# A change to a kernel

A Trainium2 kernel in raw Bass. Each change is traced through the code before it is run; then its result is given, and at the end why.

## The inputs

From the reference program:

~~~python
kernel_name = 'mk_decoder_postln_d1_seqx_r4_000eb5'
~~~

The reference program's inputs, by name, type and shape:

~~~text
x: float32 [1, 2048, 256]
ctx_1024: float32 [1, 1601, 256]
L0_attn_Wq: float32 [256, 512]
L0_attn_Wk: float32 [256, 512]
L0_attn_Wv: float32 [256, 512]
L0_attn_Wo: float32 [512, 256]
L0_attn_bo: float32 [256]
L0_xattn_Wq: float32 [256, 256]
L0_xattn_bq: float32 [256]
L0_xattn_Wk: float32 [256, 256]
L0_xattn_bk: float32 [256]
L0_xattn_Wv: float32 [256, 256]
L0_xattn_bv: float32 [256]
L0_xattn_Wo: float32 [256, 256]
L0_xattn_bo: float32 [256]
L0_ffn_gate_w: float32 [16, 256]
L0_ffn_w1: float32 [16, 128, 256]
L0_ffn_w3: float32 [16, 128, 256]
L0_ffn_w2: float32 [16, 256, 128]
L0_ffn_sw1: float32 [128, 256]
L0_ffn_sw3: float32 [128, 256]
L0_ffn_sw2: float32 [256, 128]
~~~

## The kernel

This version passes the check below. Parts that the changes do not touch are left out, as marked.

~~~python
from contextlib import ExitStack
import concourse.bass as bass
from concourse import mybir
F32 = mybir.dt.float32
BF16 = mybir.dt.bfloat16
F32R = mybir.dt.float32r
I32 = mybir.dt.int32
U32 = mybir.dt.uint32
ALU = mybir.AluOpType
ACT = mybir.ActivationFunctionType
X = mybir.AxisListType.X
XY = mybir.AxisListType.XY
P = 128
SEQ, DIM = 2048, 256
KEYS = 1601
TILES = SEQ // P
CHUNK = 512
CHUNKS = SEQ // CHUNK
TPC = CHUNK // P
DK = DIM // P
S_HEADS, S_DH = 8, 64
S_HID = S_HEADS * S_DH
SF = S_HID // P
S_SCALE = S_DH ** -0.5
C_HEADS, C_DH = 16, 16
C_SCALE = C_DH ** -0.5
GROUP = 4
GROUPS = C_HEADS // GROUP
KT = -(-KEYS // P)
LASTK = KEYS - (KT - 1) * P
VW = P // GROUP
SPLIT = 3
LEVELS = 2
SROWS = SPLIT * C_DH
# ... lines 35 to 37 left out
SIDES = 2
HALF = P // SIDES
PAIRS = GROUP // SIDES
MAIN = KEYS // CHUNK
REST = -(-(KEYS - MAIN * CHUNK) // 2) * 2
PIECES = MAIN + 1
# ... lines 44 to 51 stand in the diff
MOVE_DEN_AT = 7
DEN = CHUNK * GROUP // P
EXPERTS, HID, TOPK = 16, 128, 4
FFN = EXPERTS + 1
W_PARTS = DK + 1
GATE_FIRST = (CHUNKS - 1) * TPC
EPS = 1e-5
BATCHES = 2
TOKEN_TILES = (GATE_FIRST, TILES - GATE_FIRST)
FIRST_TOKEN = (0, GATE_FIRST)
# ... lines 62 to 66 left out
STAGE_BATCH = (0, 0, 0, 1)
# ... lines 68 to 70 left out
STAGE_HALF = tuple(n // 2 for n in STAGE_TILES)
# ... lines 72 to 88 left out
def krows(kt):
    return P if kt < KT - 1 else LASTK
# ... lines 91 to 95 left out
def decoder_layer(nc, a, out):
    with ExitStack() as ctx:
        def sb(name, shape, dt=F32):
            return ctx.enter_context(nc.sbuf_tensor(name, shape, dt))
        def sem(name):
            return ctx.enter_context(nc.semaphore(name))
# ... lines 102 to 111 left out
        def bank(n, w=1):
            return psum[:, n * CHUNK:(n + w) * CHUNK]
        NUM_BANK = 3
        x_rows = sb("x_rows", [P, TILES, ROW])
        x_sb = x_rows[:, :, 0:DIM]
# ... lines 117 to 119 left out
        ident = sb("ident", [P, P])
        half_neg = sb("half_neg", [P, TPC])
        stats = sb("stats", [P, TPC, 6])
        meanvar = sb("meanvar", [P, TPC, 2])
        var_eps = sb("var_eps", [P, TPC])
        rstd = sb("rstd", [P, TPC])
        bq_c = sb("bq_c", [P, DK])
# ... lines 127 to 133 left out
        bo_row, bv_row, boc_row = rows[:, 0, :], rows[:, 1, :], rows[:, 2, :]
# ... lines 135 to 145 left out
        before = sb("before", [P, P], F32R)
# ... lines 147 to 152 left out
        KW, VALS = C_HEADS // SIDES * KEYS, KT * C_HEADS * VW
        region1 = as_written.enter_context(nc.sbuf_tensor("region1", [P, KW + VALS], F32))
        ekT = region1[:, 0:SF * SEQ].rearrange("p (f n) -> p f n", f=SF)
        xk = region1[:, SF * SEQ:SF * SEQ + DK * S_HID].rearrange("p (k n) -> p k n", k=DK)
        vals = region1[:, KW:KW + VALS].rearrange("p (g t h w) -> p g t h w", g=GROUPS, t=KT, h=GROUP)
        region2 = as_written.enter_context(nc.sbuf_tensor("region2", [P, (3 * GROUP + 4 * PAIRS) * CHUNK], F32))
        def r2(at, n):
            return region2[:, at:at + n]
        ek = r2(0, TILES * CHUNK).rearrange("p (t n) -> p t n", t=TILES)
# ... lines 162 to 171 stand in the diff
        as_written.close()
        for_experts = ExitStack()
        w_all = for_experts.enter_context(
            nc.sbuf_tensor("w_all", [P, (EXPERTS + W_GAP) * W_PARTS, DIM], F32))
        sums = for_experts.enter_context(nc.sbuf_tensor("sums", [P, TILES, DIM], F32))
        given = for_experts.enter_context(nc.sbuf_tensor("given", [P, G_SLOTS, TOPK, DIM], F32))
        for_experts.close()
        kstack = sb("kstack", [P, C_HEADS // SIDES, KEYS], F32R)
        sb("place_of_vals_and_prob", [P, VALS + 3 * GROUP * CHUNK])
        qstack = sb("qstack", [P, 4, PAIRS, CHUNK], F32R)
        in_attention = ExitStack()
        xT = in_attention.enter_context(nc.sbuf_tensor("xT", [P, DK, SEQ], F32))
        region3 = in_attention.enter_context(nc.sbuf_tensor("region3", [P, R3], F32))
        def r3(at, n):
            return region3[:, at:at + n]
        wq_s, wk_s, wv_s = (r3(1024 * n, 1024).rearrange("p (k n) -> p k n", k=DK) for n in range(3))
        wo_s = r3(3072, 1024).rearrange("p (f n) -> p f n", f=SF)
        fold = r3(4096, 1024).rearrange("p (f n) -> p f n", f=SF)
# ... lines 190 to 195 stand in the diff
        den_c = sb("den_c", [P, DK, CHUNK])
        x2T = sb("x2T", [P, DK, CHUNK])
        w_shared = sb("w_shared", [P, W_PARTS, DIM])
        x_in = sb("x_in", [P, X_SLOTS, ROW])
        xT_in = sb("xT_in", [P, 3, DIM])
# ... lines 201 to 204 left out
        y_out = sb("y_out", [P, Y_SLOTS, DIM])
# ... lines 206 to 220 left out
        kc_ready, kc_copied, k_split, k_written, k_stacked, vc_ready, vc_copied, vals_ready, ones_written = sems(
            "kc_ready", "kc_copied", "k_split", "k_written", "k_stacked", "vc_ready", "vc_copied", "vals_ready",
            "ones_written")
        zeros_written, k_cleared, q_cleared = sems("zeros_written", "k_cleared", "q_cleared")
        (q_ready, q_centred, q_exp, qn_ready, qT_ready, qT_copied, y_ready, y_read, b_var, b_rstd,
         x1_ready, x1T_ready, x1T_copied, qp_ready, qf_copied, q_split, q_written) = sems(
# ... lines 227 to 229 left out
        q_stacked = sems(*(f"q_stacked{g}" for g in range(GROUPS)))
# ... lines 231 to 238 left out
        cleared_rows, sorted_cleared, x1_biased = sems("cleared_rows", "sorted_cleared", "x1_biased")
# ... lines 240 to 258 left out
        CHUNK_STEPS = GROUPS * KT
# ... lines 260 to 263 left out
        for c in range(CHUNKS - 1):
            first = CHUNK_STEPS * (c + 1)
# ... lines 266 to 277 left out
        for step in range(STEPS):
            STEP_SLOT.append(STEP_SLOT[-1] + GROUP + (step in EXTRA))
        def slot(s, j):
            return STEP_SLOT[s] + j
        LAST_GROUP = KT * (CHUNKS * GROUPS - 1)
        WIDE_FROM = STEP_SLOT[LAST_GROUP]
        WIDE_RING = tuple((WIDE_FROM + k) % 3 for k in range(3)) + (4, 5, 6, 7)
        assert units_until(LAST_GROUP - 3) == CHUNKS * GROUPS * UNITS
# ... lines 286 to 288 left out
            return bank(WIDE_RING[(n - WIDE_FROM) % len(WIDE_RING)])
        def emptied(s, j):
            return slot(s, j) + 1
        def extra_slot(what, arg):
# ... lines 293 to 299 stand in the diff
        for i in range(-AHEAD, len(WORK) + BEHIND):
            if i in LAST:
                IN_TURN.append(LAST[i])
            if i + AHEAD < len(WORK):
# ... lines 304 to 311 left out
        SCATTER_AT = {37 + 2 * k: divmod(k, TPC) for k in range(TOPK * TPC)}
        SORT_AT = {}
        for stage, first, pace in ((0, 114, 2), (1, 166, 1.5), (2, 196, 0.75)):
# ... lines 315 to 334 left out
        def _(sp):
            for n in range(CHUNKS):
                sp.dma_start(xT[:, :, n * CHUNK:(n + 1) * CHUNK],
                             a["xT"][:, n * CHUNK:(n + 1) * CHUNK].rearrange("(k p) n -> p k n", p=P)).then_inc(ld_xT[n], 16)
            sp.dma_start(ctxT, a["ctxT"].rearrange("(k p) n -> p k n", p=P)).then_inc(ld_ctx, 16)
            sp.dma_start(wk_c, a["L0_xattn_Wk"].rearrange("(k p) n -> p k n", p=P)).then_inc(ld_ctx, 16)
            sp.dma_start(x_sb[:, :, :], a["x"].rearrange("(t p) n -> p t n", p=P)).then_inc(ld_x, 16)
# ... lines 342 to 345 left out
            for row, name in ((bo_row, "L0_attn_bo"), (bv_row, "L0_xattn_bv"), (boc_row, "L0_xattn_bo")):
                sp.dma_start(row[:, :], a[name].rearrange("(a n) -> a n", a=1).broadcast_to([P, DIM])).then_inc(ld_bias, 16)
            sp.dma_start(bq_c[:, :], a["bq2"]).then_inc(ld_bias, 16)
# ... lines 349 to 357 left out
            for side in range(SIDES):
                sp.dma_start(kstack[HALF * side + SROWS:HALF * side + MROW, :, :].bitcast(F32).rearrange("r h n -> r (h n)"),
                             zeros_d.rearrange("(o a) b -> o (a b)", o=1)[:, 0:KW].broadcast_to([MROW - SROWS, KW])
                             ).then_inc(k_cleared, 16)
                row = HALF * side + MROW
                sp.dma_start(kstack[row:row + 1, :, :].bitcast(F32).rearrange("o h n -> o (h n)"),
                             ones_d.rearrange("(o a) b -> o (a b)", o=1)[:, 0:KW]).then_inc(k_stacked, 16)
            for f in range(DK):
                sp.wait_ge(k_split, f + 1)
                for k in range(LEVELS):
                    sp.dma_start(kparts_d[k, f * P:(f + 1) * P, :], kpart[:, k, f].bitcast(F32)).then_inc(k_written, 16)
# ... lines 369 to 398 left out
            def stack_max(G):
                sp.wait_ge(neg_ready, G + 1)
                if G >= 2:
                    sp.wait_ge(max_stacked, 16 * SIDES * (G - 1))
                sp.dma_start(max_d[G % 2].rearrange("w (a q) -> a w q", q=VW), negT[:, G % 2, :]).then_inc(max_written, 16)
                sp.wait_ge(max_written, 16 * (G + 1))
                for side in range(SIDES):
                    row = HALF * side + MROW
                    sp.dma_start(
                        qstack[row:row + 1, buffer(G), :, :].bitcast(F32).rearrange("o p n -> o (p n)"),
                        max_d[G % 2].rearrange("(o s w) n -> o s (w n)", o=2, s=SIDES)[0:1, side]).then_inc(max_stacked, 16)
            def move_num(G):
                c, g = divmod(G, GROUPS)
                k, first = divmod(g * GROUP * C_DH, P)
# ... lines 413 to 419 left out
                for h in range(GROUP):
                    sp.dma_start(num_c[first + C_DH * h:first + C_DH * (h + 1), k, :],
                                 numT[VW * h:VW * h + C_DH, :]).then_inc(num_moved, 16)
            def move_den(G):
                k, first = divmod(G % GROUPS * GROUP * C_DH, P)
# ... lines 425 to 433 left out
            for c in range(CHUNKS):
                sp.wait_ge(q_split, c + 1)
                sp.dma_start(qparts_d[:, :, c * CHUNK:(c + 1) * CHUNK].rearrange("k (f p) n -> p (k f) n", p=P),
                             qpart.bitcast(F32).rearrange("p k (f n) -> p (k f) n", f=DK)).then_inc(q_written, 16)
                if c == 0:
                    sp.wait_ge(q_written, 16)
# ... lines 440 to 456 left out
            def load_tile(i):
                kind, v = WORK[i]
                if kind == "expert":
                    b = int(v >= FIRST_SLOT[1])
                    if v in FIRST_SLOT:
                        for stage in range(STAGES):
                            if STAGE_BATCH[stage] == b:
                                for half in range(2):
                                    sp.wait_ge(scattered[stage][half], 16 * TOPK * STAGE_HALF[stage])
# ... lines 466 to 477 left out
                at = (t - FIRST_TOKEN[b]) * P * TOPK
                sp.dma_start(given[:, t % G_SLOTS, :, :],
                             given_d[b][at:at + P * TOPK, :].rearrange("(p j) n -> p j n", j=TOPK)
                             ).then_inc(ld_given[t % G_SLOTS], 16)
# ... lines 482 to 489 stand in the diff
                    stack_queries(G + 3)
                if kt == MOVE_NUM_AT and G >= 1:
                    move_num(G - 1)
                if kt == MOVE_DEN_AT and G >= 1:
                    move_den(G - 1)
                if kt == STACK_MAX_AT and G + 1 < CHUNKS * GROUPS:
                    stack_max(G + 1)
# ... lines 497 to 500 left out
                if s == KT + 6:
# ... lines 502 to 505 left out
                if s in LOADS_AT:
                    e = LOADS_AT[s]
                    if e < BELOW:
                        sp.wait_ge(ring_full, emptied(KT * G - 1, GROUP - 1))
                    else:
                        sp.wait_ge(pv_done, KT * (CHUNKS * GROUPS - 2))
# ... lines 512 to 530 left out
        def _(pool):
            k = [0]
            def link(ins):
                k[0] += 1
                ins.then_inc(pool_step, 1)
                pool.wait_ge(pool_step, k[0])
            pool.memset(context, 0.0).then_inc(zeros_ready, 1)
# ... lines 538 to 561 left out
            pool.memset(region1[:, KW:KW + VALS].rearrange("p (n w) -> p n w", w=VW)[:, :, C_DH:VW], 1.0).then_inc(zeros_ready, 1)
            for t in range(TILES):
                pool.tensor_tensor(x_sb[:, t, :], x_sb[:, t, :], bo_row[:, :], ALU.add).then_inc(x_biased, 1)
            def inverse_deviation(var, done, t, w):
                pool.wait_ge(var, t + 1)
                at = t % TPC if w == 1 else 0
                pool.tensor_tensor(rstd[:, at:at + w], var_eps[:, at:at + w], half_neg[:, 0:w],
                                   ALU.pow).then_inc(done, 1)
            def mark(stage, half, j):
                n = STAGE_HALF[stage]
                at = STAGE_FIRST[stage] + half * n
                first = at - FIRST_TOKEN[STAGE_BATCH[stage]]
                if j >= 1:
                    pool.wait_ge(scattered[stage][half], 16 * j * n)
# ... lines 576 to 578 left out
            def scatter(stage, half, t, j):
                pool.indirect_dma_start(out=sorted_d[STAGE_BATCH[stage]][:, :],
                                        out_offset=bass.IndirectOffsetOnAxis(ap=slots[:, t, j:j + 1], axis=0),
                                        in_=x_rows[:, t, :], in_offset=None).then_inc(scattered[stage][half], 16)
            def sort_row(stage, j, t):
                half, first = divmod(t, STAGE_HALF[stage])
# ... lines 585 to 587 left out
                if first == 0:
                    mark(stage, half, j)
                scatter(stage, half, STAGE_FIRST[stage] + t, j)
            def give(i):
                kind, v = WORK[i]
                if kind == "expert":
                    pool.wait_ge(y_copied, v + 1)
                    pool.indirect_dma_start(
                        out=given_d[int(v >= FIRST_SLOT[1])][:, :],
                        out_offset=bass.IndirectOffsetOnAxis(
                            ap=x_in[:, v % X_SLOTS, DIM:DIM + 1].bitcast(I32), axis=0),
                        in_=y_out[:, v % Y_SLOTS, :], in_offset=None).then_inc(y_stored[v % Y_SLOTS], 16)
            def inverse_variance(t):
# ... lines 601 to 619 stand in the diff
                      base=TOKEN_TILES[0] * P * TOPK, channel_multiplier=1).then_inc(cleared_rows, 2)
            def divide(c, k):
                pool.wait_ge(den_moved, 16 * (GROUPS * c + GROUPS // DK * (k + 1)))
                pool.wait_ge(num_moved, 16 * GROUP * (GROUPS * c + GROUPS // DK * (k + 1)))
                if c >= 1 and k == 0:
                    pool.wait_ge(ring_full, extra_slot("proj", (c - 1, TPC - 1)) + 1)
                pool.tensor_tensor(attnT[:, k, :], num_c[:, k, :], den_c[:, k, :], ALU.mult).then_inc(attn_ready, 1)
            def add_attention(c, t):
                at = TPC * c + t
                pool.wait_ge(ring_read, extra_slot("proj", (c, t)) + 1)
                pool.tensor_tensor(x_sb[:, at, :], proj[:, t, :], x_sb[:, at, :], ALU.add).then_inc(co_read, 1)
            def normalise(c):
                pool.wait_ge(c_rstd, c + 1)
                for t in range(TPC):
                    at = TPC * c + t
                    pool.tensor_scalar(x_sb[:, at, :], x_sb[:, at, :], meanvar[:, t, 0:1], rstd[:, t:t + 1],
                                       ALU.subtract, ALU.mult).then_inc(x2_ready, 1)
# ... lines 637 to 667 left out
            t, half = TILES - 1, TOPK // 2
# ... lines 669 to 674 left out
            pool.tensor_tensor(sums[:, t, :], mine[:, 0, :], sums[:, t, :], ALU.add).then_inc(last_combined, 1)
# ... lines 676 to 678 left out
        def _(act):
            act.dma_start(wk_s, a["L0_attn_Wk"].rearrange("(k p) n -> p k n", p=P)).then_inc(ld_wk, 16)
            for f in range(SF):
                act.wait_ge(kmax_ready, f + 1)
                act.activation(ekT[:, f, :], bank(4 * (f % 2), 4), ACT.Exp, bias=nkmax[:, f:f + 1],
                               accum_out=ksum[:, f:f + 1]).then_inc(k_exp, 1)
            for t in range(TILES):
                act.wait_ge(ekT_ready, t + 1)
                act.activation(ek[:, t, :], bank(4 + t % 2), ACT.Copy).then_inc(ek_copied, 1)
            act.wait_ge(xk_ready, 1)
# ... lines 689 to 729 stand in the diff
                    act.wait_ge(den_in, 16 * G)
                    act.wait_ge(num_moved, 16 * GROUP * G)
                act.activation(numT[:, :], bank(NUM_BANK), ACT.Copy).then_inc(num_copied, 1)
            def copy_proj(c, t, n):
# ... lines 734 to 736 left out
                act.activation(proj[:, t, :], ring(n)[:, 0:DIM], ACT.Copy).then_inc(ring_read, 1)
            def copy_x2T(c, k, n):
# ... lines 739 to 741 left out
                act.activation(x2T[:, k, :], ring(n), ACT.Copy).then_inc(ring_read, 1)
            def copy_logits(c, half, n):
                act.wait_ge(ring_full, n + 1)
                at = TPC * c + 2 * half
                act.activation(logits[:, at:at + 2, :].rearrange("p t e -> p (t e)"),
                               ring(n)[:, 0:2 * EXPERTS], ACT.Copy).then_inc(ring_read, 1)
            def copy_rank(stage, n):
# ... lines 749 to 752 left out
                act.activation(rank[:, 0:w, :].rearrange("p t e -> p (t e)"),
                               ring(n)[:, 0:w * EXPERTS], ACT.Copy).then_inc(ring_read, 1)
# ... lines 755 to 758 left out
            def last_x2T(k):
                act.wait_ge(x2T_ready, k + 1)
                act.activation(x2T[:, k, :], turn_bank("x2T", k), ACT.Copy).then_inc(x2T_copied, 1)
            def last_logits():
                act.wait_ge(logits_ready, 1)
                act.activation(logits[:, GATE_FIRST:TILES, :].rearrange("p t e -> p (t e)"),
                               turn_bank("logits", 0)[:, 0:TPC * EXPERTS], ACT.Copy).then_inc(logits_copied, 1)
            def last_rank():
                act.wait_ge(rank_ready, 1)
                act.wait_ge(slots_ready, STAGES - 1)
                act.activation(rank[:, 0:TPC + 1, :].rearrange("p t e -> p (t e)"),
                               turn_bank("rank", 0)[:, 0:(TPC + 1) * EXPERTS], ACT.Copy).then_inc(rank_copied, 1)
            def copy_rows(i):
# ... lines 772 to 774 left out
                act.activation(xT_in[:, i % 3, :], turn_bank("tile", i)[:, 0:DIM], ACT.Copy).then_inc(xT_copied, 1)
# ... lines 776 to 780 left out
            def copy_act(i):
# ... lines 782 to 784 left out
                act.activation(actT[:, i % 2, :], bank(i % 2)[:, 0:P], ACT.Copy).then_inc(actT_copied, 1)
            def take_out(i):
                kind, v = WORK[i]
                if kind == "expert":
                    act.wait_ge(y_done, i + 1)
                    if v >= Y_SLOTS:
# ... lines 791 to 801 stand in the diff
                    if j == (2 if s >= LAST_GROUP else 1):
                        if kt == 1 and G >= 1:
                            copy_num(G - 1)
# ... lines 805 to 808 left out
                n = slot(s, GROUP)
                if what == "proj":
                    copy_proj(*arg, n)
                elif what == "x2T":
                    copy_x2T(*arg, n)
                elif what == "logits":
# ... lines 815 to 839 left out
        def _(pe):
# ... lines 841 to 885 left out
            for f in range(SF):
# ... lines 887 to 891 left out
            cross_keys(1, 3)
            pe.wait_ge(ctx_copied, 2)
            for j in range(SF):
# ... lines 895 to 900 stand in the diff
            def max_unit(u):
                G, p, qt, n = unit(u)
                g = G % GROUPS
# ... lines 904 to 911 stand in the diff
                for at, t in enumerate(tiles):
                    for side in range(SIDES):
                        rows_of = slice(HALF * side, HALF * side + MROW)
                        mm = pe.matmul(bank(unit_bank(u) + side)[:, at * w:(at + 1) * w],
# ... lines 916 to 988 stand in the diff
                    pe.wait_ge(ring_read, n - len(WIDE_RING) + 1)
                elif k >= 3:
                    pe.wait_ge(max_read, CHUNKS * GROUPS * UNITS)
                elif n >= 3:
                    pe.wait_ge(ring_read, n - 2)
            def scores(s, j):
                G, kt = divmod(s, KT)
                g, r = G % GROUPS, krows(kt)
                n = slot(s, j)
                if kt == 0 and j == 0:
                    pe.wait_ge(max_stacked, 16 * SIDES * (G + 1))
                ring_free(n)
                p, side = divmod(j, SIDES)
# ... lines 1002 to 1004 left out
            def weigh(s, half):
# ... lines 1006 to 1008 left out
                if half == 0:
                    pe.wait_ge(ring_read, emptied(s, GROUP - 1))
# ... lines 1011 to 1017 left out
            def weigh_whole(s):
                G, kt = divmod(s, KT)
                g, r = G % GROUPS, krows(kt)
                pe.wait_ge(ring_read, emptied(s, GROUP - 1))
# ... lines 1022 to 1143 left out
            def turn_act(i):
# ... lines 1145 to 1147 left out
                pe.transpose(bank(i % 2)[:, 0:P], act_h[:, i % 2, :], ident[:, :]).then_inc(actT_ready, 1)
            def outer(i):
# ... lines 1150 to 1156 left out
                pe.matmul(bank(2 + i % 2)[:, 0:DIM], actT[:, i % 2, :], part_of(kind, v, DK),
                          start=True, stop=True).then_inc(y_done, 1)
            def behind_scores(s):
                what, arg = EXTRA.get(s, (None, None))
                n = slot(s, GROUP)
                if what == "proj":
                    out_proj(*arg, n)
                elif what == "x2T":
                    turn_x2(*arg, n)
                elif what == "logits":
                    gate_logits(*arg, n)
                elif what == "rank":
                    ring_free(n)
# ... lines 1170 to 1177 stand in the diff
                    weigh(s - 2, 0)
                for u in units[0:1]:
                    max_unit(u)
                scores(s, 0)
# ... lines 1182 to 1184 left out
                for u in units[1:]:
                    max_unit(u)
# ... lines 1187 to 1199 left out
            pe.wait_ge(max_read, CHUNKS * GROUPS * UNITS)
            for i in range(-AHEAD, len(WORK) + BEHIND):
# ... lines 1202 to 1220 left out
                if i == 2:
                    pe.wait_ge(num_copied, CHUNKS * GROUPS)
# ... lines 1223 to 1225 left out
        def _(dve):
            n = [0]
            def link(ins):
                n[0] += 1
                ins.then_inc(vec_step, 1)
                dve.wait_ge(vec_step, n[0])
            dve.memset(attnT[:, 0, :], 0.0).then_inc(idle_ready, 1)
            for f in range(SF):
                dve.wait_ge(kT_ready, f + 1)
                dve.tensor_reduce(nkmax[:, f:f + 1], bank(4 * (f % 2), 4), X, ALU.max, negate=True).then_inc(kmax_ready, 1)
            dve.wait_ge(k_exp, SF)
            link(dve.reciprocal(krec[:, :], ksum[:, :]))
            dve.wait_ge(ctx_ready, 1)
            dve.wait_ge(zeros_ready, 1)
            for half in (0, S_DH):
                dve.tensor_copy(context[half:half + S_DH, :, half:half + S_DH],
                                bank(4)[half:half + S_DH, :].rearrange("p (f n) -> p f n", f=SF)
                                [:, :, half:half + S_DH]).then_inc(ctx_copied, 1)
            dve.wait_ge(fold_ready, 1)
            for j in range(SF):
# ... lines 1246 to 1257 stand in the diff
            qmax = [small[:, 32 * b:32 * b + S_HEADS] for b in range(2)]
            qsum = [small[:, 32 * b + 8:32 * b + 8 + S_HEADS] for b in range(2)]
            qrec = [small[:, 32 * b + 16:32 * b + 16 + S_HEADS] for b in range(2)]
            def heads(ap):
                return ap.rearrange("p (h d) -> p h d", h=S_HEADS)
            def spread(ap):
                return ap.rearrange("p (h o) -> p h o", o=1).broadcast_to([P, S_HEADS, S_DH])
            def read_max(u):
                G, p, qt, n = unit(u)
                dve.wait_ge(max_scores, u + 1)
                both = bank(unit_bank(u), SIDES).rearrange("p (b n) -> p b n", b=SIDES)
                if qt is None:
                    dve.tensor_reduce(mpart[:, G % 2, :, :, p, n].rearrange("p t b -> p b t"),
                                      both[:, :, 0:TPC * REST].rearrange("p b (t n) -> p b t n", t=TPC),
# ... lines 1272 to 1296 stand in the diff
                        dve.wait_ge(q_centred, i - 1)
                        dve.wait_ge(qn_ready, i - 1)
# ... lines 1299 to 1323 stand in the diff
                                       mpart[:, G % 2].rearrange("p t s h n -> p t (s h) n"), X, ALU.max, negate=True))
                if G >= 2:
                    dve.wait_ge(max_written, 16 * (G - 1))
                dve.transpose(negT[:, G % 2, :], negmax[:, G % 2, :]).then_inc(neg_ready, 1)
            def invert(G):
                dve.wait_ge(den_in, 16 * (G + 1))
                dve.reciprocal(den[:, G % 2, :], den[:, G % 2, :]).then_inc(den_ready, 1)
            def divide_last():
                k = DK - 1
                dve.wait_ge(den_moved, 16 * CHUNKS * GROUPS)
                dve.wait_ge(num_moved, 16 * GROUP * CHUNKS * GROUPS)
                dve.tensor_tensor(attnT[:, k, :], num_c[:, k, :], den_c[:, k, :], ALU.mult).then_inc(last_attn_ready, 1)
            def add_attention(c, t):
# ... lines 1337 to 1343 left out
                dve.tensor_tensor(x_sb[:, at, :], change, x_sb[:, at, :], ALU.add).then_inc(co_read, 1)
# ... lines 1345 to 1348 left out
            def normalise(c, rsig, done):
                dve.wait_ge(rsig, c + 1)
                for t in range(TPC):
                    dve.tensor_scalar(x_sb[:, TPC * c + t, :], x_sb[:, TPC * c + t, :], meanvar[:, t, 0:1],
                                      rstd[:, t:t + 1], ALU.subtract, ALU.mult).then_inc(done, 1)
            def add_eps(sig):
                dve.tensor_scalar(var_eps[:, :], meanvar[:, :, 1], EPS, None, ALU.add).then_inc(sig, 1)
            def wide(ap, n):
                return ap.rearrange("p (t o) -> p t o", o=1).broadcast_to([P, n, EXPERTS])
            def gate_centre(c):
# ... lines 1359 to 1366 left out
                dve.tensor_tensor(work, logits[:, lo:hi, :], wide(one, n), ALU.subtract).then_inc(gate_centred, 1)
# ... lines 1368 to 1375 left out
            def gate_top(c):
                for t in range(TPC * c, TPC * (c + 1)):
                    ins = dve.max(top8[:, t, :], probs[:, t, :])
                link(ins)
            def gate_which(c):
                for t in range(TPC * c, TPC * (c + 1)):
                    ins = dve.max_index(which8[:, t, :], top8[:, t, :], probs[:, t, :])
# ... lines 1383 to 1474 left out
            def tile_owners(b):
                n = SLOT_TILES[b]
                first, other = who[:, 0, 0:n], who[:, 1, 0:n]
# ... lines 1478 to 1505 left out
            def combine(t):
                n = t % G_SLOTS
                half = TOPK // 2
# ... lines 1509 to 1675 left out
~~~

## The check

Each version is built for the chip and then run in the instruction-level simulator with its race detector on. The run must end, and the outputs must be finite and agree with the reference within bounds. A version can fail by a data race, a semaphore race, a deadlock, NaN or inf, wrong values, a read of memory that it has not written, or a refusal by the build. The simulator fills memory that was never written with NaN and refuses most reads of bytes that still belong to an earlier tile.

## Change 1, to the kernel above

~~~diff
--- before.py
+++ after.py
@@ -44,8 +44,12 @@
 UNITS = TPC * PAIRS * MAIN + PAIRS
 PER_STEP = UNITS // KT
 LEAD = KT + 2
-FIRST_UNIT_AT = TILES + 7
-UNITS_IN_LOOP = TILES + 13 - FIRST_UNIT_AT
+FRONT = TILES + 8
+TURN_Q, ATTEND, TURN_X = 1, 3, 5
+QUERIES_AT = 9
+FIRST_UNIT_AT = 14
+UNITS_IN_LOOP = 2 * (FRONT - FIRST_UNIT_AT)
+ONE_PAIR = 6
 STACK_MAX_AT = 11
 MOVE_NUM_AT = 3
 INVERT_AT = 6
@@ -162,10 +166,6 @@
         context = r2(TILES * CHUNK, SF * P).rearrange("p (f n) -> p f n", f=SF)
         kf = r2(0, DK * KEYS).rearrange("p (f n) -> p f n", f=DK)
         kpart = r2(DK * KEYS, LEVELS * DK * KEYS).bitcast(F32R).rearrange("p (k f n) -> p k f n", k=LEVELS, f=DK)
-        qexp = r2(0, 2 * S_HID).rearrange("p (b n) -> p b n", b=2)
-        qnorm = r2(1024, 2 * S_HID).rearrange("p (b n) -> p b n", b=2)
-        qsT = r2(2048, 2 * S_HID).rearrange("p (b n) -> p b n", b=2)
-        resid = r2(3072, 2 * DIM).rearrange("p (b n) -> p b n", b=2)
         qf = r2(3584, DK * CHUNK)
         qpart = r2(4608, LEVELS * DK * CHUNK).bitcast(F32R).rearrange("p (k n) -> p k n", k=LEVELS)
         prob = r2(0, 3 * GROUP * CHUNK).rearrange("p (b h n) -> p b h n", b=3, h=GROUP)
@@ -190,6 +190,8 @@
         ctxT = r3(5120, DK * KEYS).rearrange("p (k n) -> p k n", k=DK)
         wq_c, wk_c, wv_c = (r3(5120 + DK * KEYS + 512 * n, 512).rearrange("p (k n) -> p k n", k=DK)
                             for n in range(3))
+        qexp, qnorm, qsT = (r3(1024 * n, 2 * S_HID).rearrange("p (b n) -> p b n", b=2) for n in range(1, 4))
+        resid = r3(5120 + DK * KEYS + 512, 2 * DIM).rearrange("p (b n) -> p b n", b=2)
         in_attention.close()
         proj = sb("proj", [P, TPC, DIM])
         num_c = sb("num_c", [P, DK, CHUNK])
@@ -293,7 +295,18 @@
             step = next(k for k, v in EXTRA.items() if v == (what, arg))
             return slot(step, GROUP)
         def unit_bank(u):
-            return (4, 6)[u % 2]
+            if u < ONE_PAIR:
+                return 6
+            return (0 if u < UNITS else 4, 6)[u % 2]
+        def vals_bank(t):
+            return (2 if t < 5 else 6) + t % 2
+        def vals_at(i):
+            return [t for t in (2 * i + 1, 2 * i + 2) if t < KT]
+        def queries_at(i):
+            c, f = divmod(i - QUERIES_AT, TPC)
+            return [(c, f)] if 0 <= c < CHUNKS and f < DK else []
+        def units_at(i):
+            return [2 * (i - FIRST_UNIT_AT) + n for n in range(2)] if i >= FIRST_UNIT_AT else [None, None]
         LAST = {6: ("proj", 0), 8: ("proj", 1), 10: ("proj", 2), 12: ("proj", 3), 16: ("x2T", 0), 17: ("x2T", 1),
                 20: ("logits", 0), 29: ("rank", 0)}
         IN_TURN = []
@@ -482,8 +495,8 @@
             def store_row(t):
                 sp.wait_ge(out_ready, t + 1)
                 sp.dma_start(out[t * P:(t + 1) * P, :], sums[:, t, :]).then_inc(out_written, 16)
+            stack_max(0)
             stack_queries(GROUPS - 1)
-            stack_max(0)
             for s in range(STEPS):
                 G, kt = divmod(s, KT)
                 if kt == 0 and 1 <= G and G + 3 < CHUNKS * GROUPS:
@@ -601,19 +614,30 @@
                 k = t % TPC
                 pool.wait_ge(d_var, t + 1)
                 pool.tensor_tensor(rstd[:, k:k + 1], var_eps[:, k:k + 1], half_neg[:, 0:1], ALU.pow).then_inc(d_rstd, 1)
-            for t in range(TILES):
-                inverse_deviation(b_var, b_rstd, t, 1)
-            for t in range(TILES):
-                pool.wait_ge(x1T_ready, t + 1)
-                pool.tensor_tensor(x_sb[:, t, :], x_sb[:, t, :], boc_row[:, :], ALU.add).then_inc(x1_biased, 1)
-            pool.wait_ge(zeros_ready, 2)
-            for t in range(KT):
+            def add_value_bias(t):
                 r = krows(t)
                 pool.wait_ge(vc_copied, t + 1)
                 pool.tensor_tensor(vals[0:r, :, t, :, 0:C_DH], vals[0:r, :, t, :, 0:C_DH],
                                    bv_row[0:r, :].rearrange("p (g h d) -> p g h d", g=GROUPS, h=GROUP),
                                    ALU.add).then_inc(vals_ready, 1)
-            pool.wait_ge(qf_copied, DK * CHUNKS)
+            pool.wait_ge(zeros_ready, 2)
+            for i in range(FRONT):
+                for c, f in queries_at(i - 2):
+                    if f == DK - 1:
+                        pool.wait_ge(qf_copied, 2 * DK * (c + 1))
+                        if c >= 1:
+                            pool.wait_ge(q_written, 16 * c)
+                        pool.tensor_tensor(qpart[:, 1, :], qf, qpart[:, 0, :].bitcast(F32), ALU.subtract).then_inc(q_split, 1)
+                t = i - TURN_X - 1
+                if 0 <= t < TILES:
+                    pool.wait_ge(x1T_ready, t + 1)
+                    pool.tensor_tensor(x_sb[:, t, :], x_sb[:, t, :], boc_row[:, :], ALU.add).then_inc(x1_biased, 1)
+                if 0 <= i - 3 < TILES:
+                    inverse_deviation(b_var, b_rstd, i - 3, 1)
+                for t in (2 * i, 2 * i + 1):
+                    if t < KT:
+                        add_value_bias(t)
+            pool.wait_ge(qf_copied, 2 * DK * CHUNKS)
             pool.wait_ge(vc_copied, KT)
             link(pool.memset(x_in[:, :, :], 0.0))
             pool.iota(x_in[:, :, DIM:DIM + 1].bitcast(I32).rearrange("p t o -> p (t o)"), pattern=[[P, X_SLOTS]],
@@ -689,41 +713,49 @@
             for k in range(DK):
                 act.activation(xk[:, k, :], bank(6 + k), ACT.Copy).then_inc(xk_copied, 1)
             act.wait_ge(ld_bias, 16 * 7)
-            for f in range(DK):
+            def copy_keys(f):
                 act.wait_ge(kc_ready, f + 1)
                 act.activation(kf[:, f, :], psum[:, 4 * f * CHUNK:4 * f * CHUNK + KEYS], ACT.Identity,
                                bias=bk_c[:, f:f + 1]).then_inc(kc_copied, 1)
-            for i in range(TILES + 13):
+            def copy_values(t):
+                r = krows(t)
+                act.wait_ge(vc_ready, t + 1)
+                act.activation(vals[0:r, :, t, :, 0:C_DH],
+                               bank(vals_bank(t))[0:r, 0:DIM].rearrange("p (g h d) -> p g h d", g=GROUPS, h=GROUP),
+                               ACT.Copy).then_inc(vc_copied, 1)
+            copy_keys(0)
+            for i in range(FRONT):
+                for c, f in queries_at(i - 1):
+                    act.wait_ge(qp_ready, DK * c + f + 1)
+                    if c == 0:
+                        act.wait_ge(k_written, 16 * LEVELS * DK)
+                    elif f == 0:
+                        act.wait_ge(q_split, c)
+                        act.wait_ge(q_written, 16 * c)
+                    half = slice(f * CHUNK, (f + 1) * CHUNK)
+                    act.activation(qpart[:, 0, half], bank(5), ACT.Identity, bias=bq_c[:, f:f + 1]).then_inc(qf_copied, 1)
+                    act.activation(qf[:, half], bank(5), ACT.Identity, bias=bq_c[:, f:f + 1]).then_inc(qf_copied, 1)
+                if i == 0:
+                    copy_values(0)
+                for t in vals_at(i):
+                    copy_values(t)
                 if i < TILES:
                     act.wait_ge(q_centred, i + 1)
                     act.activation(qexp[:, i % 2, :], qexp[:, i % 2, :], ACT.Exp).then_inc(q_exp, 1)
-                t = i - 2
+                if i == 0:
+                    copy_keys(1)
+                t = i - TURN_X
+                if 0 <= t < TILES:
+                    act.wait_ge(x1T_ready, t + 1)
+                    act.activation(xT[:, :, t * P:(t + 1) * P],
+                                   bank(4)[:, 0:DK * P].rearrange("p (k n) -> p k n", k=DK),
+                                   ACT.Copy).then_inc(x1T_copied, 1)
+                t = i - TURN_Q
                 if 0 <= t < TILES:
                     act.wait_ge(qT_ready, t + 1)
                     if t >= 2:
                         act.wait_ge(y_ready, t - 1)
-                    act.activation(qsT[:, t % 2, :], bank(2 + t % 2), ACT.Copy).then_inc(qT_copied, 1)
-                t = i - 6
-                if 0 <= t < TILES:
-                    act.wait_ge(x1T_ready, t + 1)
-                    act.activation(xT[:, :, t * P:(t + 1) * P],
-                                   bank(5)[:, 0:DK * P].rearrange("p (k n) -> p k n", k=DK),
-                                   ACT.Copy).then_inc(x1T_copied, 1)
-                t = i - TILES
-                if 0 <= t < KT:
-                    r = krows(t)
-                    act.wait_ge(vc_ready, t + 1)
-                    act.activation(vals[0:r, :, t, :, 0:C_DH],
-                                   bank(t % 2)[0:r, 0:DIM].rearrange("p (g h d) -> p g h d", g=GROUPS, h=GROUP),
-                                   ACT.Copy).then_inc(vc_copied, 1)
-                if (i - 11) % TPC == 0 and 0 <= (i - 11) // TPC < CHUNKS:
-                    c = (i - 11) // TPC
-                    act.wait_ge(qp_ready, c + 1)
-                    if c >= 1:
-                        act.wait_ge(q_split, c)
-                    for f in range(DK):
-                        act.activation(qf[:, f * CHUNK:(f + 1) * CHUNK], bank(6 + f), ACT.Identity,
-                                       bias=bq_c[:, f:f + 1]).then_inc(qf_copied, 1)
+                    act.activation(qsT[:, t % 2, :], bank(2), ACT.Copy).then_inc(qT_copied, 1)
             def copy_num(G):
                 act.wait_ge(pv_done, KT * (G + 1))
                 if G >= 1:
@@ -791,11 +823,14 @@
                         act.wait_ge(y_stored[v % Y_SLOTS], 16 * (v // Y_SLOTS))
                     act.activation(y_out[:, v % Y_SLOTS, :], bank(2 + i % 2)[:, 0:DIM], ACT.Copy,
                                    scale=x_in[:, v % X_SLOTS, DIM + 1:DIM + 2]).then_inc(y_copied, 1)
-            act.wait_ge(q_written, 16 * CHUNKS)
             for s in range(STEPS):
                 G, kt = divmod(s, KT)
                 c, at = divmod(s, CHUNK_STEPS)
                 rows_of = krows(kt)
+                if s == 1:
+                    act.wait_ge(q_split, CHUNKS)
+                if s == 2:
+                    act.wait_ge(q_written, 16 * CHUNKS)
                 if s >= 3:
                     act.wait_ge(pv_done, s - 2)
                 for j in range(GROUP):
@@ -895,6 +930,26 @@
                 mm = pe.matmul(bank(4 + j // 2)[:, (j % 2) * DIM:(j % 2 + 1) * DIM], context[:, j, :],
                                wo_s[:, j, :], start=True, stop=True)
             mm.then_inc(fold_ready, 1)
+            def query(i):
+                if i >= 2:
+                    pe.wait_ge(q_centred, i - 1)
+                for k in range(DK):
+                    mm = pe.matmul(bank(i % 2), xT[:, k, i * P:(i + 1) * P], wq_s[:, k, :],
+                                   start=(k == 0), stop=(k == DK - 1))
+                mm.then_inc(q_ready, 1)
+            def value(t):
+                if t >= 2:
+                    pe.wait_ge(vc_copied, t - 1)
+                if t == 5:
+                    pe.wait_ge(kc_copied, 2)
+                r = krows(t)
+                for k in range(DK):
+                    mm = pe.matmul(bank(vals_bank(t))[0:r, 0:DIM], ctxT[:, k, t * P:t * P + r], wv_c[:, k, :],
+                                   start=(k == 0), stop=(k == DK - 1))
+                mm.then_inc(vc_ready, 1)
+            pe.wait_ge(kc_copied, 1)
+            value(0)
+            query(0)
             pe.wait_ge(fold_copied, 1)
             cross_keys(1, 0)
             cross_keys(1, 1).then_inc(kc_ready, 1)
@@ -904,8 +959,19 @@
                 if u % UNITS == 0:
                     pe.wait_ge(q_stacked[g], 16 * SPLIT * SIDES * (G // GROUPS + 1))
                     pe.wait_ge(q_cleared, 16 * SIDES * (1 if G < GROUPS - 1 else 2))
-                if u >= 2:
+                if u == 0:
+                    pe.wait_ge(vc_copied, KT)
+                    pe.wait_ge(k_stacked, 16 * (SPLIT + 1) * SIDES)
+                    pe.wait_ge(k_cleared, 16 * SIDES)
+                elif u < ONE_PAIR:
+                    pe.wait_ge(max_read, u)
+                else:
                     pe.wait_ge(max_read, u - 1)
+                if u == ONE_PAIR:
+                    pe.wait_ge(q_centred, TILES)
+                if u == UNITS:
+                    pe.wait_ge(x1T_copied, TILES)
+                    pe.wait_ge(qf_copied, 2 * DK * CHUNKS)
                 tiles = range(TPC) if qt is None else (qt,)
                 w = REST if qt is None else CHUNK
                 keys = slice(KEYS - REST, KEYS) if qt is None else slice(n * CHUNK, (n + 1) * CHUNK)
@@ -916,73 +982,56 @@
                                        qstack[rows_of, buffer(G), p, t * P:(t + 1) * P],
                                        kstack[rows_of, g * PAIRS + p, keys], start=True, stop=True)
                 mm.then_inc(max_scores, 1)
-            pe.wait_ge(kc_copied, 1)
-            for i in range(TILES + 13):
-                if i < TILES:
-                    if i >= 2:
-                        pe.wait_ge(q_centred, i - 1)
-                    for k in range(DK):
-                        mm = pe.matmul(bank(i % 2), xT[:, k, i * P:(i + 1) * P], wq_s[:, k, :],
-                                       start=(k == 0), stop=(k == DK - 1))
-                    mm.then_inc(q_ready, 1)
-                t = i - 2
-                if 0 <= t < TILES:
-                    pe.wait_ge(qn_ready, t + 1)
-                    if t >= 2:
-                        pe.wait_ge(qT_copied, t - 1)
-                    for f in range(SF):
-                        mm = pe.transpose(bank(2 + t % 2)[:, f * P:(f + 1) * P],
-                                          qnorm[:, t % 2, f * P:(f + 1) * P], ident[:, :])
-                    mm.then_inc(qT_ready, 1)
-                t = i - 3
+            for i in range(FRONT):
+                first, second = units_at(i)
+                if first is not None:
+                    max_unit(first)
+                if 0 < i < TILES:
+                    query(i)
+                t = i - ATTEND
                 if 0 <= t < TILES:
                     pe.wait_ge(qT_copied, t + 1)
                     if t == 0:
-                        pe.wait_ge(kc_copied, 2)
-                    if t >= 1:
+                        pe.wait_ge(vc_copied, 4)
+                    else:
                         pe.wait_ge(y_read, t)
                     for f in range(SF):
-                        mm = pe.matmul(bank(4)[:, 0:DIM], qsT[:, t % 2, f * P:(f + 1) * P], fold[:, f, :],
+                        mm = pe.matmul(bank(3)[:, 0:DIM], qsT[:, t % 2, f * P:(f + 1) * P], fold[:, f, :],
                                        start=(f == 0), stop=(f == SF - 1))
                     mm.then_inc(y_ready, 1)
-                t = i - 6
+                t = i - TURN_X
                 if 0 <= t < TILES:
                     pe.wait_ge(x1_ready, t + 1)
-                    if t >= 1:
+                    if t == 0:
+                        pe.wait_ge(kc_copied, 2)
+                    else:
                         pe.wait_ge(x1T_copied, t)
                     for k in range(DK):
-                        mm = pe.transpose(bank(5)[:, k * P:(k + 1) * P], x_sb[:, t, k * P:(k + 1) * P], ident[:, :])
+                        mm = pe.transpose(bank(4)[:, k * P:(k + 1) * P], x_sb[:, t, k * P:(k + 1) * P], ident[:, :])
                     mm.then_inc(x1T_ready, 1)
-                if (i - 10) % TPC == 0 and 0 <= (i - 10) // TPC < CHUNKS:
-                    c = (i - 10) // TPC
+                for t in vals_at(i):
+                    value(t)
+                t = i - TURN_Q
+                if 0 <= t < TILES:
+                    pe.wait_ge(qn_ready, t + 1)
+                    if t == 0:
+                        pe.wait_ge(vc_copied, 5)
+                    else:
+                        pe.wait_ge(qT_copied, t)
+                    for f in range(SF):
+                        mm = pe.transpose(bank(2)[:, f * P:(f + 1) * P],
+                                          qnorm[:, t % 2, f * P:(f + 1) * P], ident[:, :])
+                    mm.then_inc(qT_ready, 1)
+                if second is not None:
+                    max_unit(second)
+                for c, f in queries_at(i):
                     pe.wait_ge(x1T_copied, TPC * (c + 1))
-                    if c >= 1:
-                        pe.wait_ge(qf_copied, DK * c)
-                    for f in range(DK):
-                        for k in range(DK):
-                            mm = pe.matmul(bank(6 + f), wq_c[:, k, f * P:(f + 1) * P],
-                                           xT[:, k, c * CHUNK:(c + 1) * CHUNK], start=(k == 0), stop=(k == DK - 1))
+                    if c + f >= 1:
+                        pe.wait_ge(qf_copied, 2 * (DK * c + f))
+                    for k in range(DK):
+                        mm = pe.matmul(bank(5), wq_c[:, k, f * P:(f + 1) * P],
+                                       xT[:, k, c * CHUNK:(c + 1) * CHUNK], start=(k == 0), stop=(k == DK - 1))
                     mm.then_inc(qp_ready, 1)
-                t = i - TILES
-                if 0 <= t < KT:
-                    if t == 0:
-                        pe.wait_ge(q_centred, TILES)
-                    if t >= 2:
-                        pe.wait_ge(vc_copied, t - 1)
-                    r = krows(t)
-                    for k in range(DK):
-                        mm = pe.matmul(bank(t % 2)[0:r, 0:DIM], ctxT[:, k, t * P:t * P + r], wv_c[:, k, :],
-                                       start=(k == 0), stop=(k == DK - 1))
-                    mm.then_inc(vc_ready, 1)
-                if i >= FIRST_UNIT_AT:
-                    u = i - FIRST_UNIT_AT
-                    if u == 0:
-                        pe.wait_ge(k_stacked, 16 * (SPLIT + 1) * SIDES)
-                        pe.wait_ge(k_cleared, 16 * SIDES)
-                        pe.wait_ge(y_read, TILES)
-                    if u == 1:
-                        pe.wait_ge(qf_copied, DK * CHUNKS)
-                    max_unit(u)
             def ring_free(n):
                 k = n - WIDE_FROM
                 if k >= len(WIDE_RING):
@@ -1170,8 +1219,9 @@
                     ranks(arg[1], ring(n)).then_inc(ring_full, 1)
             for u in range(UNITS_IN_LOOP, units_until(-1)):
                 max_unit(u)
-            pe.wait_ge(vc_copied, KT)
             pe.wait_ge(vals_ready, KT)
+            pe.wait_ge(y_read, TILES)
+            pe.wait_ge(max_read, UNITS)
             for s in range(LAST_GROUP):
                 units = list(range(units_until(s - 1), units_until(s)))
                 if s >= 2:
@@ -1246,12 +1296,13 @@
                 ins = dve.tensor_scalar(fold[:, j, :], bank(4 + j // 2)[:, (j % 2) * DIM:(j % 2 + 1) * DIM],
                                         krec[:, j:j + 1], S_SCALE, ALU.mult, ALU.mult)
             ins.then_inc(fold_copied, 1)
-            for f in range(DK):
+            def split_keys(f):
                 dve.wait_ge(kc_copied, f + 1)
                 link(dve.tensor_scalar(kpart[:, 0, f, :], kf[:, f, :], C_SCALE, None, ALU.mult))
-                ins = dve.scalar_tensor_tensor(out=kpart[:, 1, f, :], in0=kf[:, f, :], scalar=C_SCALE,
-                                               in1=kpart[:, 0, f, :].bitcast(F32), op0=ALU.mult, op1=ALU.subtract)
-                ins.then_inc(k_split, 1)
+                dve.scalar_tensor_tensor(out=kpart[:, 1, f, :], in0=kf[:, f, :], scalar=C_SCALE,
+                                         in1=kpart[:, 0, f, :].bitcast(F32), op0=ALU.mult,
+                                         op1=ALU.subtract).then_inc(k_split, 1)
+            split_keys(0)
             def norm_stats(r, at, last, signal):
                 link(dve.bn_stats(stats[:, at, :], r))
                 link(dve.bn_aggr(meanvar[:, at, :], stats[:, at, :]))
@@ -1272,25 +1323,10 @@
                                       X, ALU.max).then_inc(max_read, 1)
                 else:
                     dve.tensor_reduce(mpart[:, G % 2, qt, :, p, n], both, X, ALU.max).then_inc(max_read, 1)
-            for i in range(TILES + 13):
-                t = i - 4
-                if 0 <= t < TILES:
-                    dve.wait_ge(y_ready, t + 1)
-                    dve.wait_ge(x_biased, t + 1)
-                    if t == 0:
-                        dve.wait_ge(k_written, 16 * LEVELS * DK)
-                    if t >= 2:
-                        dve.wait_ge(x1_ready, t - 1)
-                    dve.tensor_tensor(resid[:, t % 2, :], bank(4)[:, 0:DIM], x_sb[:, t, :], ALU.add).then_inc(y_read, 1)
-                    dve.wait_ge(y_read, t + 1)
-                    norm_stats(resid[:, t % 2, :], t % TPC, None, None)
-                    dve.tensor_scalar(var_eps[:, t % TPC:t % TPC + 1], meanvar[:, t % TPC, 1:2], EPS, None,
-                                      ALU.add).then_inc(b_var, 1)
-                t = i - 5
-                if 0 <= t < TILES:
-                    dve.wait_ge(b_rstd, t + 1)
-                    dve.tensor_scalar(x_sb[:, t, :], resid[:, t % 2, :], meanvar[:, t % TPC, 0:1],
-                                      rstd[:, t % TPC:t % TPC + 1], ALU.subtract, ALU.mult).then_inc(x1_ready, 1)
+            for i in range(FRONT):
+                first, second = units_at(i)
+                if first is not None:
+                    read_max(first)
                 if i < TILES:
                     dve.wait_ge(q_ready, i + 1)
                     if i >= 2:
@@ -1299,25 +1335,34 @@
                     link(dve.tensor_reduce(qmax[i % 2], heads(bank(i % 2)), X, ALU.max))
                     dve.tensor_tensor(heads(qexp[:, i % 2, :]), heads(bank(i % 2)), spread(qmax[i % 2]),
                                       ALU.subtract).then_inc(q_centred, 1)
-                t = i - 1
+                t = i - 4
                 if 0 <= t < TILES:
-                    dve.wait_ge(q_exp, t + 1)
-                    link(dve.tensor_reduce(qsum[t % 2], heads(qexp[:, t % 2, :]), X, ALU.add))
-                    link(dve.reciprocal(qrec[t % 2], qsum[t % 2]))
+                    dve.wait_ge(b_rstd, t + 1)
+                    dve.tensor_scalar(x_sb[:, t, :], resid[:, t % 2, :], meanvar[:, t % TPC, 0:1],
+                                      rstd[:, t % TPC:t % TPC + 1], ALU.subtract, ALU.mult).then_inc(x1_ready, 1)
+                t = i - 3
+                if 0 <= t < TILES:
+                    dve.wait_ge(y_ready, t + 1)
+                    dve.wait_ge(x_biased, t + 1)
                     if t >= 2:
-                        dve.wait_ge(qT_ready, t - 1)
-                    dve.tensor_tensor(heads(qnorm[:, t % 2, :]), heads(qexp[:, t % 2, :]), spread(qrec[t % 2]),
+                        dve.wait_ge(x1_ready, t - 1)
+                    dve.tensor_tensor(resid[:, t % 2, :], bank(3)[:, 0:DIM], x_sb[:, t, :], ALU.add).then_inc(y_read, 1)
+                    dve.wait_ge(y_read, t + 1)
+                    norm_stats(resid[:, t % 2, :], t % TPC, None, None)
+                    dve.tensor_scalar(var_eps[:, t % TPC:t % TPC + 1], meanvar[:, t % TPC, 1:2], EPS, None,
+                                      ALU.add).then_inc(b_var, 1)
+                if second is not None:
+                    read_max(second)
+                if i == 3:
+                    split_keys(1)
+                if i < TILES:
+                    dve.wait_ge(q_exp, i + 1)
+                    link(dve.tensor_reduce(qsum[i % 2], heads(qexp[:, i % 2, :]), X, ALU.add))
+                    link(dve.reciprocal(qrec[i % 2], qsum[i % 2]))
+                    if i >= 2:
+                        dve.wait_ge(qT_ready, i - 1)
+                    dve.tensor_tensor(heads(qnorm[:, i % 2, :]), heads(qexp[:, i % 2, :]), spread(qrec[i % 2]),
                                       ALU.mult).then_inc(qn_ready, 1)
-                if (i - 12) % TPC == 0 and 0 <= (i - 12) // TPC < CHUNKS:
-                    c = (i - 12) // TPC
-                    if c == CHUNKS - 1:
-                        for u in range(UNITS_IN_LOOP):
-                            read_max(u)
-                    dve.wait_ge(qf_copied, DK * (c + 1))
-                    if c >= 1:
-                        dve.wait_ge(q_written, 16 * c)
-                    link(dve.tensor_copy(qpart[:, 0, :], qf))
-                    dve.tensor_tensor(qpart[:, 1, :], qf, qpart[:, 0, :].bitcast(F32), ALU.subtract).then_inc(q_split, 1)
             def finish_max(G):
                 dve.wait_ge(max_read, UNITS * (G + 1))
                 link(dve.tensor_reduce(negmax[:, G % 2, 0:TPC * GROUP].rearrange("p (h t) -> p t h", t=TPC),
~~~

### Trace

1. The diff, in order.
- Constants: FRONT = TILES + 8 replaces TILES + 13; stage offsets TURN_Q, ATTEND, TURN_X = 1, 3, 5; QUERIES_AT = 9; FIRST_UNIT_AT = 14; UNITS_IN_LOOP; ONE_PAIR = 6.
- qexp, qnorm, qsT and resid move from region2 to region3.
- `unit_bank`, `vals_bank`, `vals_at`, `queries_at`, `units_at` are new or rewritten.
- SP: `stack_max(0)` now precedes `stack_queries(GROUPS - 1)`.
- Pool: one loop over FRONT holds the qpart level-1 subtract (q_split), the boc bias, rstd and the value bias.
- ACT: copies of keys, values and queries (bank 5 to qpart[0] and qf), xT (bank 4) and qsT (bank 2) in one loop; the q_written wait moves to s == 2, and a q_split wait appears at s == 1.
- PE: `query`, `value` and a reordered loop on banks 0 to 7; new waits in `max_unit` and ahead of the score steps.
- DVE: `split_keys`, reordered front, units read in pairs; the old qpart split block is removed.

2. Numbers. TILES = 16, CHUNK = 512, CHUNKS = 4, TPC = 4, DK = 2, KT = 13, LASTK = 65, UNITS = 4*2*3 + 2 = 26, FRONT = 24, UNITS_IN_LOOP = 20.

3. Do the moved buffers collide with live data? qexp takes floats 1024..2047 of region3 (wk_s), qnorm 2048..3071 (wv_s), qsT 3072..4095 (wo_s). resid starts at 5120 + 3202 + 512 = 8834 and ends at 9346, exactly wk_c. DVE first writes qexp after `dve.wait_ge(q_ready, 1)`, and query(0) is issued behind the wk_s matmuls; the Trainium skill (TensorE page) says matmuls complete in program order. resid is first written after y_ready 1, which follows cross_keys(1, 1), the last printed reader of wk_c. qsT is written after qT_ready 1, behind the fold matmuls. These hold.

4. x_in and its neighbours lie over region3 after `in_attention.close()`. Pool's memset waits `pool.wait_ge(qf_copied, 2 * DK * CHUNKS)` = 16. That count needs the last query matmul, hence x1T_copied 16, x1_ready 16 and y_ready 16, so the last reads of qexp, qsT and resid are behind it.

5. PSUM banks 0 to 3. query(i) uses bank i%2, guarded by q_centred i - 1. value(0) uses bank 2 after kc_copied 1. Values 1 to 4 use banks 3, 2, 3, 2. TURN_Q on bank 2 waits vc_copied 5 at t = 0; ATTEND on bank 3 waits vc_copied 4. ACT copies values 3 and 4 at i = 1 before it waits for qT_ready 1, so no cycle arises there.

6. Banks 4 to 7. value(5) goes to bank 7 behind kc_copied 2. TURN_X on bank 4 waits kc_copied 2. Queries on bank 5 start at i = 9, behind that in PE order. Unit 0 on banks 6 and 7 waits vc_copied 13. Unit 6 moves to banks 0 and 1, at i = 17, with `pe.wait_ge(q_centred, TILES)`. Unit 26 uses 4 and 5, behind x1T_copied 16 and qf_copied 16. Each handover has a named wait.

7. Early order across engines. DVE at i = 3 needs y_ready 1, produced by PE at i = 3. Pool serves b_var 1 at i = 3, and DVE consumes b_rstd 1 at i = 4. Pool's bias for t = 0 is at i = 6, after PE's transpose at i = 5. The front starts.

8. The query pipeline, by hand. `queries_at(i)` computes divmod(i - 9, 4) and keeps f < 2:
- c = 0: i = 9 (f = 0), 10 (f = 1)
- c = 1: i = 13, 14
- c = 2: i = 17, 18
- c = 3: i = 21, 22

PE issues at these i, the last being 22, inside range(24). ACT uses `queries_at(i - 1)`, so its last trip is i = 23, still inside. qf_copied reaches 2*2*4 = 16.

9. Pool uses `queries_at(i - 2)` and acts only when `f == DK - 1`. c = 0 is served at i = 12, c = 1 at 16, c = 2 at 20. c = 3 requires i - 2 = 22, that is i = 24. Does `for i in range(FRONT)` reach 24? FRONT = 16 + 8 = 24, so the last trip is i = 23, where queries_at(21) gives (3, 0) and f = 0 fails the test. The subtract for chunk 3 is never emitted, and q_split stops at 3.

10. Does another instruction raise q_split? The removed DVE block ran at (i - 12) % 4 == 0, its last trip i = 24 inside the old range(29), and gave four increments. The new DVE loop has none. After the Pool loop the code goes directly to `pool.wait_ge(qf_copied, 2 * DK * CHUNKS)` and the x_in memset, with no tail for the last chunk. No printed line supplies the fourth.

11. Who needs it? SP: `for c in range(CHUNKS): sp.wait_ge(q_split, c + 1)`; at c = 3 it waits for 4. SP therefore never writes the fourth qparts and never reaches `stack_max(0)`, which follows this loop. max_stacked stays at 0, so PE stops in scores(0, 0) at `pe.wait_ge(max_stacked, 16 * SIDES * (G + 1))` = 32. ACT is held at s = 0 on scores that never come; even past that, s == 1 waits `q_split, CHUNKS`. No progress can come from any of these queues.

12. Is something met before this hang? Chunks 0 to 2: ACT rewrites qpart[0] and qf at f == 0 only behind `q_split, c` and `q_written, 16 * c`, and Pool writes qpart[1] behind qf_copied 4(c + 1) and q_written 16c. For c = 0, k_written 64 covers the kpart bytes underneath. split_keys(0) writes kpart floats up to 8005 of region2, below context at 8192; split_keys(1), which does cross it, comes at i = 3, after fold_copied. Var_eps and meanvar slots t % 4 are reused only after b_rstd of four tiles earlier.

13. Can unit 0 itself block the front? At i = 14 PE needs q_stacked0, fed by q_split 1 from Pool's i = 12. Pool's earlier trips need x1T_ready up to 6 and b_var up to 9, from PE at i up to 11. No cycle forms there. The stacking lines are left out.

14. Weighing. The printed races all have waits that close them. The missing fourth q_split increment is independent of schedule: three increments against waits for 4 on SP and ACT. The forecast is a hang near the end of the query stage, before the first score step, with no output produced.

Verdict before the run: it deadlocks (chance of passing: 3 in 100).

### Result

The version deadlocked.

~~~text
DeadlockException: Deadlock detected!
simulate(): machine quiescent with 56 timeline(s) still parked — deadlock:
  core 0 I-1005: parked on SemWait { wait: SyncWait { sync_type: semaphore, id: 170, ant_name: Some("den_moved"), wait_mode: sem_ge_imm, wait_value: Some(32), wait_reg: None }, receive_overhead_ns: 8 }
  core 0 I-123: parked on SemWait { wait: SyncWait { sync_type: semaphore, id: 151, ant_name: Some("q_split"), wait_mode: sem_ge_imm, wait_value: Some(4), wait_reg: None }, receive_overhead_ns: 0 }
  core 0 I-15502: parked on SemWait { wait: SyncWait { sync_type: semaphore, id: 157, ant_name: Some("max_scores"), wait_mode: sem_ge_imm, wait_value: Some(32), wait_reg: None }, receive_overhead_ns: 7 }
[cut]
~~~

## Trying a fix

Steps 8 to 11 found this fault: Pool's trip i = 24 is missing. The message shows SP's `q_split` wait for 4; DVE's `max_scores` 32 and Pool's `den_moved` 32 are consequences. The rest is cut. Pool alone needs one more trip, since ACT and PE finish by i = 23.

~~~diff
--- before.py
+++ after.py
@@ -622,5 +622,5 @@
                                    ALU.add).then_inc(vals_ready, 1)
             pool.wait_ge(zeros_ready, 2)
-            for i in range(FRONT):
+            for i in range(FRONT + 1):
                 for c, f in queries_at(i - 2):
                     if f == DK - 1:
~~~

At i = 24, `queries_at(22)` gives (3, 1), so Pool waits for `qf_copied` 16 and `q_written` 48, both reachable, and raises `q_split` to 4. The other stages of that trip fall outside their bounds, so no count is exceeded. SP can then reach `stack_max(0)`. The remaining risk is a fault in the score steps or the experts that the hang hid: region2 and region3 are reused there, and some waits are in left-out lines. Chance of passing: 82 in 100.

The patched version passed the check.

The run confirms that the missing Pool trip was the fault and that no second one stood behind it in the simulator; the patched version was not run on a chip. The patch cures it and gives up no part of the change. A tail subtract behind Pool's loop was another place.

## Why change 1 failed

The rule comes from the code: a wait for 4 cannot pass when the program holds three increments, whatever the schedule. Before the change the DVE split ran at `(i - 12) % TPC == 0` in a loop over `TILES + 13`, which took in the last chunk. A chip would hang too (not run); the Trainium skill's page on debugging hangs lists an unsatisfiable semaphore wait as a usual cause.

The trace in hindsight. Step 9 decided it, by running Pool's last trip. Step 10 excluded another incrementer, and step 11 carried the count to the waits for 4. The `max_scores` wait for 32 fits PE stopping in `scores(0, 0)` before it issues unit 31. The `den_moved` wait fits Pool having left the front loop. That settles step 13's doubt about a front cycle, which rested partly on the left-out stacking lines. Step 11's claim that ACT is held at s = 0 likely rests on a wait in a left-out line. The pass of the patched version bears out step 14's weighing that the printed races are closed.

To carry over. When a software-pipelined loop is shortened or a stage moves to another engine at a new offset, compute the last trip each engine's stage needs and compare it with the loop bound. Then count the increments against the largest wait on that semaphore.
